# A change to a kernel

A Trainium2 kernel in Tile. Each change is traced through the code before it is run; then its result is given, and at the end why.

## The inputs

The reference program's inputs, by name, type and shape:

~~~text
x: float32 [1, 48, 48, 768]
L0_conv_qkv_w: float32 [768, 2304]
L0_conv_qkv_b: float32 [2304]
L0_conv_proj_w: float32 [768, 768]
L0_conv_proj_b: float32 [768]
L0_conv_rel_pos_h: float32 [95, 64]
L0_conv_rel_pos_w: float32 [95, 64]
L0_conv_ln1_g: float32 [768]
L0_conv_ln1_b: float32 [768]
L0_conv_ln2_g: float32 [768]
L0_conv_ln2_b: float32 [768]
L0_conv_mlp_w1: float32 [768, 3072]
L0_conv_mlp_b1: float32 [3072]
L0_conv_mlp_w2: float32 [3072, 768]
L0_conv_mlp_b2: float32 [768]
L1_conv_w1: float32 [2, 8, 96, 96]
L1_conv_b1: float32 [2, 8, 96]
L1_conv_w2: float32 [2, 8, 96, 96]
L1_conv_b2: float32 [2, 8, 96]
~~~

## The kernel

This version passes the check below. Parts that the changes do not touch are left out, as marked.

~~~python
from contextlib import ExitStack
from functools import partial
import concourse.bass as bass
import concourse.tile as tile
from concourse import mybir
from concourse.bass import ds, ts
from concourse._compat import with_exitstack
F32 = mybir.dt.float32
F32R = mybir.dt.float32r
I32 = mybir.dt.int32
AF = mybir.ActivationFunctionType
ALU = mybir.AluOpType
AX = mybir.AxisListType
PSUM = bass.MemoryType.PSUM
DRAM = bass.MemoryType.DRAM
P = 128
HW = 48
T = HW * HW
NT = T // P
C = 768
NC = C // P
HD = 64
SG = 768
FF = 4 * C
FCH = 256
TB = 768
G = 384
NB = 8
BS = C // NB
CH = C // 2
KW = HW // 2 + 1
LAM = 0.01
LOW = -3.0e38
BIG = 1.0e15
V_LN1G, V_LN1B, V_LN2G, V_LN2B, V_QB, V_KB, V_VB, V_B1 = 0, 6, 12, 18, 24, 30, 36, 42
V_N = V_B1 + FF // P
# ... lines 37 to 62 left out
):
    nc = tc.nc
    def balanced_copy(i, dst, src):
        if i % 2:
            nc.scalar.copy(dst, src)
        else:
            nc.vector.tensor_copy(dst, src)
    const = ctx.enter_context(tc.tile_pool(name="const", bufs=1))
    ident = const.tile([P, P], F32, name="ident")
    nc.sync.dma_start(out=ident, in_=c_ident)
    vec = const.tile([P, V_N], F32, name="vec")
    nc.sync.dma_start(out=vec, in_=vecs)
    eps = const.tile([P, 1], F32, name="eps")
    nc.vector.memset(eps, 1e-5)
    ones = const.tile([P, P], F32, name="ones")
    nc.vector.memset(ones, 1.0)
    def col(i):
        return vec[:, i : i + 1]
    dram = ctx.enter_context(tc.tile_pool(name="scratch", bufs=1, space=DRAM))
    z1 = [dram.tile([HW * 2 * KW, CH], F32, name=f"z1_{k}") for k in range(2)]
    z2 = [dram.tile([HW * 2 * KW, CH], F32, name=f"z2_{k}") for k in range(2)]
    q_d = [dram.tile([P, T], F32, name=f"q_d{i}") for i in range(NC)]
    k_d = [dram.tile([P, T], F32, name=f"k_d{i}") for i in range(NC)]
    v_d = dram.tile([T, C], F32, name="v_d")
    oT = dram.tile([C, T], F32, name="oT")
    big1 = ctx.enter_context(tc.tile_pool(name="big1", bufs=1))
    main = big1.tile([P, NT * C], F32, name="main")
    x1 = main.rearrange("p (t c) -> p t c", t=NT)
    shared = big1.tile([P, NC * TB + 9 * G], F32, name="shared")
    xt = shared[:, : NC * TB].rearrange("p (c t) -> p c t", c=NC)
    xs = shared[:, NC * TB :].rearrange("p (k c t) -> p k c t", k=3, c=3)
    def normalise(pool, src, hat=None):
        stats = pool.tile([P, 2, 6], F32, name="stats")
        for i in range(2):
            nc.vector.bn_stats(stats[:, i, :], src[:, ts(i, C // 2)])
        mv = pool.tile([P, 2], F32, name="mv")
        nc.vector.bn_aggr(mv, stats.rearrange("p a b -> p (a b)"))
        rstd = pool.tile([P, 1], F32, name="rstd")
        nc.scalar.activation(rstd, mv[:, 1:2], AF.Sqrt, bias=eps)
        nc.vector.reciprocal(rstd, rstd)
        if hat is None:
            hat = pool.tile([P, C], F32, name="hat", bufs=4)
        nc.vector.tensor_scalar(hat, src, mv[:, 0:1], rstd, ALU.subtract, ALU.mult)
        return hat
    def transposed(psum, hats, dst, g, gcol, bcol, tag):
        for c in range(NC):
            tp = psum.tile([P, G], F32, name="tp", tag=tag)
# ... lines 110 to 119 left out
    def left(eng, a11, a12, a21, a22, s):
        eng.tensor_tensor(s[0], a21, a22, ALU.add)
        eng.tensor_tensor(s[1], s[0], a11, ALU.subtract)
        eng.tensor_tensor(s[2], a12, s[1], ALU.subtract)
        eng.tensor_tensor(a21, a11, a21, ALU.subtract)
    def right(eng, b11, b12, b21, b22, t):
        eng.tensor_tensor(t[0], b12, b11, ALU.subtract)
        eng.tensor_tensor(t[1], b22, t[0], ALU.subtract)
        eng.tensor_tensor(t[2], b21, t[1], ALU.subtract)
        eng.tensor_tensor(b12, b22, b12, ALU.subtract)
    def sums_of_tokens(xt, xs):
        lo, hi = xt[:, 0:3], xt[:, 3:6]
        right(
            nc.vector, lo[:, :, :G], lo[:, :, G:], hi[:, :, :G], hi[:, :, G:],
            [xs[:, i] for i in range(3)],
        )
    def parts_of_tokens(xt, xs, at=slice(None)):
        blocks = [xt[:, ds(3 * i, 3), ts(j, G)] for i, j in ((0, 0), (1, 0), (0, 1), (1, 1))]
        return [a[:, :, at] for a in (*blocks, *(xs[:, i] for i in range(3)))]
    blocks = x.rearrange("(a h b w) c -> a b h w c", h=8, b=3, w=16)
    def by_rows(a):
        return a.rearrange("p (h b w) -> p b h w", h=8, b=3, w=16)
    def by_blocks(a):
        return a.rearrange("p (b h w) -> p b h w", h=8, b=3, w=16)
    with ExitStack() as flag_scope:
        flag_pool = flag_scope.enter_context(tc.tile_pool(name="flag", bufs=1))
        sums = flag_pool.tile([P, NC * (T // G)], F32, name="sums")
        inverse = flag_pool.tile([P, G], F32, name="inverse")
        nc.vector.memset(inverse, 0.0)
        col_parts = flag_pool.tile([P, 2 * T], F32, name="col_parts")
        col_hi, col_lo = (col_parts[:, ts(i, T)].bitcast(F32R) for i in range(2))
        pw = col_parts.rearrange("p (c f) -> p c f", c=NC)
        with ExitStack() as att:
            cst = att.enter_context(tc.tile_pool(name="att_const", bufs=1))
            relT = cst.tile([P, 2, 2, 112], F32, name="relT")
            select = cst.tile([P, 2, P], F32R, name="select")
            r_pool = att.enter_context(tc.tile_pool(name="att_r", bufs=2))
            b_pool = att.enter_context(tc.tile_pool(name="att_b", bufs=3))
            banks = {}
            def small_bank(name):
                return banks["small"].tile([P, G], F32, name=name, tag="small")
            copies = [0]
            def two_parts(hi, lo, src):
                both = shared[:, ds(3 * T + (copies[0] % 2) * G, G)]
                copies[0] += 1
                dims = {f"x{i}": k for i, k in enumerate(src.shape[1:])}
                names = " ".join(dims)
                both = both.rearrange(f"p ({names}) -> p {names}", **dims)
                nc.scalar.copy(both, src)
                nc.scalar.copy(hi, src)
                nc.vector.tensor_tensor(lo, both, hi.bitcast(F32), ALU.subtract)
            heads = {}
            def fetch_values(pr):
                nc.sync.dma_start(
                    out=heads[pr][2], in_=v_d[:, ts(pr, P)].rearrange("(k p) f -> p k f", p=P)
                )
            def fetch(pr, pool=None):
                if pool is None:
                    three = [shared[:, ts(i, T)] for i in range(3)]
                else:
                    three = [pool.tile([P, T], F32, name=name) for name in ("qT", "kT", "v")]
                qT, kT, v = three
                nc.sync.dma_start(out=qT, in_=q_d[pr])
                nc.sync.dma_start(out=kT, in_=k_d[pr])
                heads[pr] = qT, kT, v.rearrange("p (k f) -> p k f", k=NT)
            def columns(pr, i):
                qT = heads[pr][0].rearrange("p (c b h w) -> p b w c h", c=6, b=3, h=8)
                ps = small_bank("wp").rearrange("p (w c h) -> p w c h", w=8, h=8)
                for r in range(8):
                    w = 8 * i + r
                    for j in range(2):
                        nc.tensor.matmul(
                            ps[ts(j, 64), r], relT[:, j, 1, 47 - w : 111 - w],
                            qT[:, w // 16, w % 16], start=True, stop=True,
                        )
                hi, lo = (
                    a.rearrange("p (c b h w) -> p b w c h", c=6, b=3, h=8)[
                        :, i // 2, ds(8 * (i % 2), 8)
                    ]
                    for a in (col_hi, col_lo)
                )
                two_parts(hi, lo, ps)
            ready = {}
            def relative(pr, c):
                qT = heads[pr][0][:, ts(c, G)].rearrange("p (b h w) -> p h b w", b=3, h=8)
                hp = small_bank("hp")
                ps = hp.rearrange("p (b h w) -> p h b w", b=3, h=8)
                for r in range(8):
                    h = 8 * c + r
                    for j in range(2):
                        nc.tensor.matmul(
                            ps[ts(j, 64), r], relT[:, j, 0, 47 - h : 111 - h], qT[:, r],
                            start=True, stop=True,
                        )
                row_hi = r_pool.tile([P, G], F32R, name="row_hi")
                row_lo = r_pool.tile([P, G], F32R, name="row_lo")
                two_parts(row_hi, row_lo, hp)
                terms = b_pool.tile([P, 3, 3, G], F32R, name="terms")
                ready[pr, c] = terms
                for j in range(2):
                    for n, (row, column) in enumerate(((row_hi, col_hi), (row_lo, col_lo))):
                        for i in range(3):
                            rows = ds(64 * j + 16 * i, 16)
                            nc.sync.dma_start(
                                out=terms[ds(64 * j + 16 * n, 16), i].bitcast(F32),
                                in_=row[rows].bitcast(F32).unsqueeze(1).to_broadcast([16, 3, G]),
                            )
                            nc.sync.dma_start(
                                out=terms[ds(64 * j + 32 + 16 * n, 16), :, i].bitcast(F32),
                                in_=column[rows, ts(c, G)].bitcast(F32)
                                .unsqueeze(1).to_broadcast([16, 3, G]),
                            )
            def constants():
                nc.vector.memset(relT, 0.0)
                for j in range(2):
                    nc.sync.dma_start(out=relT[ts(j, 64), j], in_=rel)
                nc.vector.tensor_scalar(relT, relT, HD**0.5, None, ALU.mult)
                raw = shared[:, ds(3 * T + 2 * G, 2 * P)].rearrange("p (a k) -> p a k", a=2)
                for j in range(2):
                    nc.sync.dma_start(out=raw[ts(j, 64)], in_=c_select)
                nc.vector.tensor_copy(select, raw)
            def queries_keys_values(qkv):
                size = 0
                def view(*shape):
                    nonlocal size
                    n = 1
                    for k in shape:
                        n *= k
                    size += n
                    a = main[:, ds(size - n, n)]
                    if len(shape) == 2:
                        return a.rearrange("p (a b) -> p a b", b=shape[1])
                    return a.rearrange("p (a b c) -> p a b c", b=shape[1], c=shape[2])
                xt, xs = view(NC, TB), view(3, 3, G)
                pairs = [(view(NC, 2, P), view(3, 3, P)) for _ in range(2)]
                wpool = qkv.enter_context(tc.tile_pool(name="qkv_w", bufs=1))
                stage = qkv.enter_context(tc.tile_pool(name="qkv_out", bufs=7))
                upool = qkv.enter_context(tc.tile_pool(name="qkv_u", bufs=2))
                ln1 = qkv.enter_context(tc.tile_pool(name="ln1", bufs=3))
                psum = qkv.enter_context(tc.tile_pool(name="ps_qkv", bufs=1, space=PSUM))
                banks["small"] = qkv.enter_context(tc.tile_pool(name="ps_q", bufs=2, space=PSUM))
                wv = wpool.tile([P, NC, C], F32, name="wv")
                wvs = wpool.tile([P, 3, 3, CH], F32, name="wvs")
                def weights_of_values():
                    nc.sync.dma_start(
                        out=wv, in_=qkv_w[:, ds(2 * C, C)].rearrange("(c p) f -> p c f", p=P)
                    )
                    left(
                        nc.gpsimd, wv[:, 0:3, :CH], wv[:, 3:6, :CH], wv[:, 0:3, CH:], wv[:, 3:6, CH:],
                        [wvs[:, i] for i in range(3)],
                    )
                def weights_of(pr, slot):
                    w, ws = pairs[slot]
                    for i in range(2):
                        nc.sync.dma_start(
                            out=w[:, :, i],
                            in_=qkv_w[:, ds(i * C + pr * P, P)].rearrange("(c p) f -> p c f", p=P),
                        )
                    left(
                        nc.gpsimd, w[:, 0:3, 0], w[:, 3:6, 0], w[:, 0:3, 1], w[:, 3:6, 1],
                        [ws[:, i] for i in range(3)],
                    )
                    return w, ws
                arrived = {}
                def arrive(g):
                    x3 = b_pool.tile([P, 3, C], F32, name="x3", tag="terms")
                    for i in range(3):
                        nc.sync.dma_start(out=x3[:, i], in_=blocks[g, i])
                        normalise(ln1, x3[:, i], x3[:, i])
                    arrived[g] = x3
                def channels_first(g):
                    x3 = arrived[g]
                    for c0 in range(0, NC, 2):
                        tp = [psum.tile([P, G], F32, name=f"m{c0 % 4 + j}") for j in range(2)]
# ... lines 294 to 306 left out
                def seven(product):
                    bank = [psum.tile([P, G], F32, name=f"m{i}") for i in range(4)]
                    def made(i, k, first):
                        product(bank[i], k, first)
                        return bank[i]
                    m1 = upool.tile([P, G], F32, name="m1")
                    nc.scalar.copy(m1, made(0, 1, True))
                    u = upool.tile([P, G], F32, name="u")
                    nc.vector.tensor_tensor(u, made(1, 6, True), m1, ALU.add)
                    u7 = upool.tile([P, G], F32, name="u7")
# ... lines 317 to 321 left out
                def queries_and_keys(p, pr, slot):
                    w, ws = weights_of(pr, slot)
                    b11, b21, t3, b22, t1, t2, t4 = parts_of_tokens(xt, xs)
                    a11, a12, s3, a22 = (w[:, ds(3 * j, 3), i] for i in range(2) for j in range(2))
                    s1, s2, s4 = (ws[:, i] for i in range(3))
                    pairs_of = {
                        1: (a11, b11), 2: (a12, b21), 3: (s4, b22), 4: (a22, t4),
                        5: (s1, t1), 6: (s2, t2), 7: (s3, t3),
                    }
                    def product(bank, k, first):
                        a, b = pairs_of[k]
                        for c in range(3):
                            nc.tensor.matmul(
                                bank, a[:, c, :], b[:, c, :], start=(first and c == 0),
                                stop=(c == 2), skip_group_check=not first,
                            )
                    for i, j, bank, other in seven(product):
                        bias = col((V_QB, V_KB)[i - 1] + pr)
                        o = stage.tile([P, G], F32, name="o")
                        if other is None:
                            nc.scalar.activation(o, bank, AF.Identity, bias=bias)
                        else:
                            nc.vector.scalar_tensor_tensor(o, bank, bias, other, ALU.add, ALU.add)
                        nc.sync.dma_start(
                            out=(q_d, k_d)[i - 1][pr][:, ds(p * TB + (j - 1) * G, G)], in_=o
                        )
                def values(p, i):
                    b11, b21, t3, b22, t1, t2, t4 = parts_of_tokens(xt, xs, ts(i, P))
                    a11, a12, s3, a22 = (
                        wv[:, ds(3 * j, 3), ts(k, CH)] for k in range(2) for j in range(2)
                    )
                    s1, s2, s4 = (wvs[:, k] for k in range(3))
# ... lines 354 to 356 left out
                    }
                    def product(bank, k, first):
                        a, b = pairs_of[k]
                        for c in range(3):
                            nc.tensor.matmul(
                                bank, a[:, c, :], b[:, c, :], start=(first and c == 0),
                                stop=(c == 2), skip_group_check=not first,
                            )
                    for k, j, bank, other in seven(product):
                        o = stage.tile([P, G], F32, name="o")
                        if other is None:
                            nc.scalar.copy(o, bank)
                        else:
                            nc.vector.tensor_tensor(o, bank, other, ALU.add)
                        t = 6 * p + 3 * (j - 1) + i
                        nc.sync.dma_start(out=v_d[ts(t, P), ts(k - 1, CH)], in_=o)
# ... lines 373 to 390 left out
                                weights_of_values()
                            queries_and_keys(p, i, slot % 2)
                            slot += 1
                        if n == 1 and p < 2:
                            for g in (2 * p + 2, 2 * p + 3):
                                arrive(g)
                        if p == 2 and n == 0:
                            fetch(0)
                        elif p == 2 and n in (2, 3, 4):
                            for j in (0, 1):
                                columns(0, 2 * (n - 2) + j)
                        elif p == 2 and n in (5, 6, 7):
                            relative(0, n - 5)
                            if n == 6:
                                fetch_values(0)
            with tc.manual_schedule(engines={mybir.EngineType.PE}):
                with ExitStack() as qkv:
                    queries_keys_values(qkv)
                psum = att.enter_context(tc.tile_pool(name="ps_att", bufs=1, space=PSUM))
                banks["small"] = psum
                kv_b = att.enter_context(tc.tile_pool(name="att_kv_b", bufs=1))
                o_pool = att.enter_context(tc.tile_pool(name="att_o", bufs=2))
                kv = [None, kv_b]
                exps = main.rearrange("p (n j q) -> p n j q", n=18, j=2)
                RUN = 9
                def scores(pr, c, kt, p):
                    qT, kT = heads[pr][:2]
                    a, b = divmod(kt, 3)
                    sp = psum.tile([P, 2, 512], F32, name="sp", bufs=3)
                    for j in range(2):
                        at = slice(64 * j, 64 * j + 64)
                        nc.tensor.matmul(
                            sp[:, j, :G], kT[at, ts(kt, P)], qT[at, ts(c, G)],
                            start=True, stop=False,
                        )
                    for j in range(2):
                        at = slice(64 * j, 64 * j + 64)
                        nc.tensor.matmul(
                            sp[:, j, :G], select[at, a % 2], ready[pr, c][at, a // 2, b],
                            start=False, stop=True,
                        )
                    nc.scalar.activation(p, sp[:, :, :G], AF.Exp, scale=HD**-0.5)
                def products(op, v, kt0, ps, first):
                    for i in range(first, first + 3):
                        for j in range(2):
                            nc.tensor.matmul(
                                op[ts(j, 64)], v[:, kt0 + i, ts(j, 64)], ps[i][:, j, :],
                                start=(kt0 + i == 0), stop=(kt0 + i == NT - 1),
                            )
                def set_aside(op):
                    ot = o_pool.tile([P, G], F32, name="ot")
                    nc.scalar.copy(ot, op)
                    return ot
                def finish(pr, c, acc, ot):
                    den = small_bank("den")
                    for j in range(2):
                        nc.tensor.matmul(
                            den[ts(j, 64)], ones[:, 0:64], acc[:, j, :], start=True, stop=True
                        )
                    at = pr * (T // G) + c
                    rden = o_pool.tile([P, G], F32, name="rden", bufs=1)
                    nc.scalar.activation(
                        rden, den, AF.Identity, accum_out=sums[:, at : at + 1]
                    )
                    nc.vector.scalar_tensor_tensor(
                        ot, rden, col(V_VB + pr), ot, ALU.mult, ALU.add
                    )
                    nc.vector.reciprocal(rden, rden)
                    o = o_pool.tile([P, G], F32, name="o")
                    nc.vector.tensor_tensor(by_rows(o), by_blocks(ot), by_blocks(rden), ALU.mult)
                    nc.gpsimd.tensor_tensor(inverse, inverse, rden, ALU.add)
                    nc.sync.dma_start(out=oT[ts(pr, P), ts(c, G)], in_=o)
                runs = [(pr, c, u) for pr in range(NC) for c in range(T // G) for u in range(2)]
                waiting = done = op = acc = None
                for n, (pr, c, u) in enumerate(runs):
# ... lines 466 to 471 left out
                    if u == 0:
                        acc = o_pool.tile([P, 2, G], F32, name="acc")
                    made = []
                    for i in range(RUN):
# ... lines 476 to 478 left out
                        if kt:
                            nc.vector.tensor_tensor(acc, made[0] if kt == 1 else acc, p, ALU.add)
                        made.append(p)
                    small = []
                    if u and c < 3:
                        small.append(partial(relative, pr, c + 3))
                    if pr < NC - 1:
                        if (c, u) in ((3, 1), (4, 0), (4, 1)):
                            i = 2 * (2 * (c - 3) + u - 1)
                            small += [partial(columns, pr + 1, i), partial(columns, pr + 1, i + 1)]
                        if (c, u) == (5, 0):
                            small += [partial(relative, pr + 1, 0), partial(relative, pr + 1, 1)]
                        if (c, u) == (5, 1):
                            small.append(partial(relative, pr + 1, 2))
                    if u and done:
                        small.insert(1, partial(finish, *done))
                    for i in range(3):
                        if waiting and i:
                            products(*waiting, 3 * (i - 1))
                        if i < len(small):
                            small[i]()
                    if waiting:
                        products(*waiting, 6)
                        if u == 0:
                            done = (*runs[n - 1][:2], done_acc, set_aside(waiting[0]))
                    if u == 0:
                        op = psum.tile([P, G], F32, name="op")
# ... lines 506 to 511 left out
        ln2 = flag_scope.enter_context(tc.tile_pool(name="ln2", bufs=4))
        for i in range(4):
            ln2.tile([P, C], F32, name="hat")
        pj = flag_scope.enter_context(tc.tile_pool(name="proj", bufs=6))
        def residual(t):
            nc.sync.dma_start(out=x1[:, t, :], in_=x[ts(t, P), :])
            nc.gpsimd.tensor_tensor(x1[:, t, :], x1[:, t, :], pb, ALU.add)
        def outputs(t, og=None):
            if og is None:
                og = pj.tile([P, NC, P], F32, name="og")
            nc.sync.dma_start(out=og, in_=oT[:, ts(t, P)].rearrange("(c p) t -> p c t", p=P))
            return og
        def projected(psum, t, og):
            for k in range(2):
                pp = psum.tile([P, CH], F32, name="pp", tag="o")
                for c in range(NC):
                    nc.tensor.matmul(
                        pp, og[:, c, :], pw[:, c, ts(k, CH)], start=(c == 0), stop=(c == NC - 1)
                    )
                half = x1[:, t, ts(k, CH)]
                nc.vector.tensor_tensor(half, pp, half, ALU.add)
        EARLY = NT // 2
        with tc.tile_pool(name="ps_flag", bufs=1, space=PSUM) as psum, tc.tile_pool(
            name="ps_early", bufs=2, space=PSUM
        ) as psum_early, tc.manual_schedule(engines={mybir.EngineType.PE}):
            early = {t: outputs(t) for t in range(3)}
            pb = pj.tile([P, C], F32, name="pb", bufs=1)
            nc.sync.dma_start(out=pb, in_=proj_b[0, :].partition_broadcast(P))
            b2 = pj.tile([P, C], F32, name="b2_early", bufs=1)
# ... lines 541 to 543 left out
            total = flag_pool.tile([P, 2], F32, name="total")
            nc.vector.tensor_reduce(total[:, 0:1], sums, AX.X, ALU.add)
            nc.vector.tensor_reduce(total[:, 1:2], inverse, AX.X, ALU.add)
            within = flag_pool.tile([P, 2], F32, name="within")
            nc.vector.tensor_scalar(within, total, BIG, None, ALU.is_lt)
            both = flag_pool.tile([P, 1], F32, name="both")
            nc.vector.tensor_tensor(both, within[:, 0:1], within[:, 1:2], ALU.mult)
            for t in range(1, EARLY):
                if t == 2:
                    line = psum.tile([1, P], F32, name="line")
                    nc.tensor.transpose(line, both, ident)
                    all_f = flag_pool.tile([1, 1], F32, name="all_f")
                    nc.vector.tensor_reduce(all_f, line, AX.X, ALU.min)
                    all_i = flag_pool.tile([1, 1], I32, name="all_i")
# ... lines 558 to 564 left out
        with tc.If(safe < 1):
            with ExitStack() as att:
                xnT = main.rearrange("p (c t) -> p c t", c=NC)
                with tc.tile_pool(name="g_ln1", bufs=3) as ln1, tc.tile_pool(
                    name="g_ps_ln1", bufs=2, space=PSUM
                ) as psum:
                    for g in range(T // G):
                        hats = []
                        for i in range(3):
                            xi = ln1.tile([P, C], F32, name="g_xt")
                            nc.sync.dma_start(out=xi, in_=x[ts(3 * g + i, P), :])
                            hats.append(normalise(ln1, xi))
                        transposed(psum, hats, xnT, g, V_LN1G, V_LN1B, tag="m")
                psum = att.enter_context(tc.tile_pool(name="ps_gen", bufs=2, space=PSUM))
                cst = att.enter_context(tc.tile_pool(name="gen_const", bufs=1))
                w_pool = att.enter_context(tc.tile_pool(name="gen_w", bufs=1))
                q_pool = att.enter_context(tc.tile_pool(name="gen_q", bufs=1))
                p_pool = att.enter_context(tc.tile_pool(name="gen_p", bufs=2))
                s_pool = att.enter_context(tc.tile_pool(name="gen_s", bufs=2))
                relT = cst.tile([HD, 2, 112], F32, name="g_relT")
                nc.sync.dma_start(out=relT, in_=rel)
                kb = cst.tile([P, NC], F32, name="g_kb")
                nc.vector.tensor_scalar(kb, vec[:, V_KB : V_KB + NC], HD**-0.5, None, ALU.mult)
# ... lines 588 to 590 left out
                for pr in range(NC):
                    w3 = []
                    for n, name in enumerate(("g_wq", "g_wk", "g_wv")):
                        w = w_pool.tile([P, NC, P], F32, name=name)
                        nc.sync.dma_start(
                            out=w,
                            in_=qkv_w[:, ds(n * C + pr * P, P)].rearrange("(c p) f -> p c f", p=P),
                        )
                        w3.append(w)
                    wq, wk, wv = w3
                    vb = w_pool.tile([P, P], F32, name="g_vb")
                    nc.sync.dma_start(out=vb, in_=v_b[0, ts(pr, P)].partition_broadcast(P))
                    for g in range(T // G):
                        kp = psum.tile([P, G], F32, name="g_kp", tag="m")
# ... lines 605 to 615 left out
                        )
                    v = shared[:, ds(2 * T, T)].rearrange("p (k f) -> p k f", k=NT)
                    for g in range(T // G):
                        vp = psum.tile([P, 3, P], F32, name="g_vp", tag="m")
# ... lines 620 to 628 left out
                    for sg in range(T // SG):
                        q_aug = [
                            q_pool.tile([112, SG], F32, name=f"q_aug{j}", tag=f"q_aug{j}", bufs=2)
                            for j in range(2)
                        ]
                        for i in range(2):
                            qp = psum.tile([P, G], F32, name="qp", tag="m")
                            for c in range(NC):
                                nc.tensor.matmul(
                                    qp, wq[:, c, :], xnT[:, c, ds(sg * SG + i * G, G)],
                                    start=(c == 0), stop=(c == NC - 1),
                                )
# ... lines 641 to 648 left out
                        for i in range(2):
                            hp = psum.tile([P, G], F32, name="g_hp", tag="m")
                            for r in range(8):
                                h = sg * 16 + i * 8 + r
                                for j in range(2):
                                    nc.tensor.matmul(
                                        hp[ts(j, 64), ts(r, HW)],
                                        relT[:, 0, 47 - h : 111 - h],
                                        q_aug[j][0:64, ds((i * 8 + r) * HW, HW)],
                                        start=True, stop=True,
                                    )
                            nc.scalar.copy(q_aug[0][64:112, ts(i, G)], hp[0:48, :])
                            nc.vector.tensor_copy(q_aug[1][64:112, ts(i, G)], hp[64:112, :])
                        rwT = q_pool.tile([P, SG], F32, name="rwT")
                        q_by_w = [q.rearrange("p (h w) -> p w h", w=HW) for q in q_aug]
                        rwT_by_w = rwT.rearrange("p (h w) -> p w h", w=HW)
                        for i in range(2):
                            wp = psum.tile([P, 24, 16], F32, name="g_wp", tag="m")
                            for r in range(24):
                                w = i * 24 + r
                                for j in range(2):
                                    nc.tensor.matmul(
                                        wp[ts(j, 64), r, :],
                                        relT[:, 1, 47 - w : 111 - w],
                                        q_by_w[j][0:64, w, :],
                                        start=True, stop=True,
                                    )
                            balanced_copy(i, rwT_by_w[:, ts(i, 24), :], wp)
                        rw = q_pool.tile([P, SG // P, P], F32, name="rw")
                        for i in range(2):
                            rp = psum.tile([P, 3, P], F32, name="g_rp", tag="m")
# ... lines 680 to 682 left out
                        for j in range(2):
                            for qt in range(SG // P):
                                s = p_pool.tile([P, T], F32, name="s")
                                mx = s_pool.tile([P, T // G], F32, name="mx")
                                by_col = (
                                    rw[:, qt, ds(64 * j, HW)].unsqueeze(1).to_broadcast([P, 8, HW])
                                )
                                for g in range(T // G):
                                    sp = psum.tile([P, G], F32, name="g_sp", tag="s")
# ... lines 692 to 700 left out
                                nmx = s_pool.tile([P, 1], F32, name="nmx")
                                nc.vector.tensor_reduce(nmx, mx, AX.X, ALU.max, negate=True)
                                den = s_pool.tile([P, 1], F32, name="g_den")
                                nc.scalar.activation(s, s, AF.Exp, bias=nmx, accum_out=den)
                                rden = s_pool.tile([P, 1], F32, name="rden")
                                nc.vector.reciprocal(rden, den)
                                diag = s_pool.tile([P, P], F32, name="diag")
                                nc.gpsimd.tensor_scalar(diag, ident, rden, None, ALU.mult)
                                op = psum.tile([P, P], F32, name="g_op", tag="o")
                                for kg in range(NT // 3):
                                    tp = psum.tile([P, 3, P], F32, name="tpp", tag="t")
                                    for i in range(3):
                                        nc.tensor.transpose(tp[:, i, :], s[:, ts(3 * kg + i, P)], ident)
                                    pT = s_pool.tile([P, 3, P], F32, name="pT", bufs=4)
# ... lines 715 to 721 left out
                                bp = psum.tile([P, P], F32, name="bp", tag="m")
                                nc.tensor.matmul(bp, ones, diag, start=True, stop=True)
                                rows = slice(64 * j, 64 * j + 64)
                                bc = s_pool.tile([P, P], F32, name="bc")
                                nc.scalar.copy(bc[rows, :], bp[rows, :])
                                ot = s_pool.tile([P, P], F32, name="ot_g")
                                nc.vector.tensor_tensor(ot[rows, :], op[rows, :], bc[rows, :], ALU.mult)
                                nc.sync.dma_start(
                                    out=oT[ds(pr * P + 64 * j, 64), ds(sg * SG + qt * P, P)],
                                    in_=ot[rows, :],
                                )
            with tc.tile_pool(name="g_ps_proj", bufs=2, space=PSUM) as psum:
# ... lines 734 to 739 left out
        with tc.tile_pool(name="ps_proj", bufs=2, space=PSUM) as psum:
            hats = []
            for t in range(EARLY, NT):
                projected(psum, t, later[t] if t in later else outputs(t))
                n = t - EARLY
                if n < 6:
                    hats.append(normalise(ln2, x1[:, n, :]))
                    nc.gpsimd.tensor_tensor(x1[:, n, :], x1[:, n, :], b2, ALU.add)
                if n in (2, 5):
# ... lines 749 to 752 left out
    with ExitStack() as mlp:
        bias = mlp.enter_context(tc.tile_pool(name="mlp_const", bufs=1))
        b2 = bias.tile([P, C], F32, name="b2")
        nc.sync.dma_start(out=b2, in_=mlp_b2[0, :].partition_broadcast(P))
        rows_dft = bias.tile([P, 6, 2 * 2 * KW], F32, name="rows_dft")
        nc.sync.dma_start(out=rows_dft, in_=c_rows)
        psum = mlp.enter_context(tc.tile_pool(name="ps_mlp", bufs=1, space=PSUM))
        hpool = mlp.enter_context(tc.tile_pool(name="mlp_h", bufs=2))
        upool = mlp.enter_context(tc.tile_pool(name="mlp_u", bufs=2))
        wpool = mlp.enter_context(tc.tile_pool(name="mlp_w", bufs=2))
        n_f = FF // FCH
        kept = {}
        def hidden(p, n):
            w = wpool.tile([P, NC, FCH], F32, name="w1")
# ... lines 767 to 769 left out
            ws = wpool.tile([P, 3, 3, P], F32, name="w1s")
            a11, a12, a21, a22 = (w[:, ds(3 * j, 3), ts(i, P)] for i in range(2) for j in range(2))
            left(nc.gpsimd, a11, a12, a21, a22, [ws[:, i] for i in range(3)])
            v = wpool.tile([P, 2, C], F32, name="w2")
# ... lines 774 to 776 left out
            vs = wpool.tile([P, 3, CH], F32, name="w2s")
# ... lines 778 to 781 left out
            h = hpool.tile([P, 2, TB], F32, name="hT")
            hs = hpool.tile([P, 3, G], F32, name="hs", bufs=1)
            kept[p, n] = h, hs, v, vs
            bank = [psum.tile([P, G], F32, name=f"h{i}") for i in range(4)]
            def product(i, a, b, start):
                for c in range(3):
                    nc.tensor.matmul(
                        bank[i], a[:, c, :], b[:, c, :],
                        start=(start and c == 0), stop=(c == 2), skip_group_check=not start,
                    )
            def gelu(i, k, src):
                nc.scalar.activation(
                    h[:, i, ts(k, G)], src, AF.Gelu, bias=col(V_B1 + 2 * n + i)
                )
            def summed(src, other, name, bufs=2):
                t = upool.tile([P, G], F32, name=name, bufs=bufs)
                nc.vector.tensor_tensor(t, src, other, ALU.add)
                return t
            b11, b21, t3, b22, t1, t2, t4 = parts_of_tokens(xt, xs)
            s1, s2, s4 = (ws[:, i] for i in range(3))
            product(0, a11, b11, True)
            m1 = upool.tile([P, G], F32, name="m1")
            nc.scalar.copy(m1, bank[0])
            product(1, s2, t2, True)
            u = summed(bank[1], m1, "u")
            yield
            product(2, a21, t3, True)
            u7 = summed(bank[2], u, "u7")
            product(3, s1, t1, True)
            gelu(1, 1, summed(bank[3], u7, "c", 3))
            yield
            product(0, a12, b21, False)
            gelu(0, 0, bank[0])
            product(2, a22, t4, False)
            gelu(1, 0, summed(bank[2], u, "c", 3))
            product(3, s4, b22, False)
            gelu(0, 1, summed(bank[3], u, "c", 3))
            left(
                nc.vector, h[:, 0, :G], h[:, 1, :G], h[:, 0, G:], h[:, 1, G:],
# ... lines 821 to 824 left out
        def added(p, n, i):
            h, hs, v, vs = kept[p, n]
            bank = [psum.tile([P, CH], F32, name=f"o{k}") for k in range(4)]
            if n == 0:
                acc[i] = upool.tile([P, CH], F32, name=f"acc{i}", bufs=1)
            a11, a12, s3, a22 = (
                h[:, f, ds(k * G + i * P, P)] for f, k in ((0, 0), (1, 0), (0, 1), (1, 1))
            )
            s1, s2, s4 = (hs[:, k, ts(i, P)] for k in range(3))
# ... lines 834 to 839 left out
            def product(k, a, b, start, *into):
                nc.tensor.matmul(bank[k], a, b, start=start, stop=True, skip_group_check=not start)
                for dst in into:
                    nc.vector.tensor_tensor(dst, bank[k], dst, ALU.add)
            nc.tensor.matmul(bank[0], a11, b11, start=True, stop=True)
            if n == 0:
                nc.vector.tensor_copy(acc[i], bank[0])
            else:
                nc.vector.tensor_tensor(acc[i], bank[0], acc[i], ALU.add)
            product(1, s2, t2, True, acc[i])
            product(2, s3, t3, True, x22)
# ... lines 851 to 858 left out
        def rows_forward(p):
            for k in range(2):
                for g in (2 * p, 2 * p + 1):
                    for a, parts in enumerate(((0,), (1, 2), (3, 4), (5,))):
                        zp = psum.tile([2 * 2 * KW, CH], F32, name="zp", tag=f"o{a}")
# ... lines 864 to 868 left out
                        zt = upool.tile([2 * 2 * KW, CH], F32, name="zt", bufs=4)
# ... lines 870 to 872 left out
        def normalised(p, i):
            t = 6 * p + i
            hats[i] = hpool.tile([P, C], F32, name="hat2", bufs=6)
            normalise(upool, x1[:, t, :], hats[i])
            nc.gpsimd.tensor_tensor(x1[:, t, :], x1[:, t, :], b2, ALU.add)
        def turned():
            for j in range(2):
                for c in range(NC):
                    tp = psum.tile([P, G], F32, name="tp2", tag=f"h{c % 4}")
# ... lines 882 to 908 left out
    with ExitStack() as sp:
        psum = sp.enter_context(tc.tile_pool(name="ps_spec", bufs=2, space=PSUM))
        cst = sp.enter_context(tc.tile_pool(name="spec_const", bufs=1))
        zin = sp.enter_context(tc.tile_pool(name="spec_in", bufs=2))
        mid = sp.enter_context(tc.tile_pool(name="spec_mid", bufs=2))
        size = 0
        def view(rows, *shape):
            nonlocal size
            n = 1
            for k in shape:
                n *= k
            size += n
            names = "abc"[: len(shape)]
            dims = dict(zip(names, shape))
            return shared[:rows, ds(size - n, n)].rearrange(
                f"p ({' '.join(names)}) -> p {' '.join(names)}", **dims
            )
# ... lines 926 to 933 left out
        d1 = cst.tile([BS, 2, NB], F32, name="d1")
# ... lines 935 to 948 left out
        NBH = NB // 2
        class Unit:
            def __init__(self, half, k0):
                self.half, self.k0 = half, k0
                self.nk = min(4, KW - k0)
                self.n = self.nk * HW
                self.zz = []
            def load(self):
                self.zi = zin.tile([2 * HW, 4, CH], F32, name="zi", bufs=3)
                nc.sync.dma_start(
                    out=self.zi[:, : self.nk, :],
                    in_=z1_h[self.half][:, self.k0 : self.k0 + self.nk, :],
                )
            def columns(self, i):
                if i == 0:
                    self.xf = mid.tile([BS, NBH, 2, 4, HW], F32, name="xf")
                if i >= self.nk:
                    return
                fp = psum.tile([BS, NBH, 2, HW], F32, name="fp", tag="f")
                for b in range(NBH):
                    nc.tensor.matmul(
                        fp[:, b].rearrange("p t h -> p (t h)"), self.zi[:, i, ts(b, BS)], cols,
                        start=True, stop=True,
                    )
                balanced_copy(i, self.xf[:, :, :, i, :], fp)
            def first(self, i):
                if i == 0:
                    self.o1 = mid.tile([BS, NBH, 2, 4 * HW], F32, name="o1")
# ... lines 977 to 980 left out
                lp = psum.tile([BS, 2, 4 * HW], F32, name="lp", tag="l")
# ... lines 982 to 994 left out
            def second(self, i):
                k, b = 2 * (i // 2), 2 * (i % 2)
                if k >= self.nk:
                    return
                m = min(2, self.nk - k) * HW
                if b == 0:
                    self.zz.append(mid.tile([2 * HW, NBH, 2, BS], F32, name="zz", bufs=5))
                zz = self.zz[-1]
                at = NBH * self.half + b
                mp = psum.tile([2 * HW, 2, 2, BS], F32, name="mp2", tag="m")
                for e in range(2):
                    dst = mp[:m, e].rearrange("p t o -> p (t o)")
                    for t, w in enumerate((a2, a2i)):
                        nc.tensor.matmul(
                            dst, self.o1[:, b + e, t, ds(k * HW, m)],
                            w[:, at + e].rearrange("p t o -> p (t o)"),
                            start=(t == 0), stop=(t == 1),
# ... lines 1012 to 1014 left out
                cl = mid.tile([2 * HW, C // 2], F32, name="cl", bufs=3)
                nc.vector.tensor_scalar(cl[:m], flat, LAM, -LAM, ALU.min, ALU.max)
                nc.gpsimd.tensor_tensor(flat, flat, cl[:m], ALU.subtract)
            def back(self, i):
                k, t = 2 * (i // 2), i % 2
                if k >= self.nk:
                    return
                m = min(2, self.nk - k) * HW
                zz = self.zz[i // 2]
                if t == 0:
                    self.y = mid.tile([2 * HW, 2, CH], F32, name="y", bufs=3)
                yp = psum.tile([2 * HW, NBH, BS], F32, name="yp", tag="y")
# ... lines 1027 to 1036 left out
        def rows_back(half, g):
            zo = zin.tile([4 * KW, 4, CH], F32, name="zo", bufs=3)
# ... lines 1039 to 1042 left out
            for i in range(3):
                yt = mid.tile([P, CH], F32, name="yt", bufs=4)
                rp = psum.tile([P, CH], F32, name="rps", tag="f")
# ... lines 1046 to 1054 left out
        def pieces(gens):
            for gen in gens:
                yield from gen
# ... lines 1058 to 1072 left out
def _constants():
# ... lines 1074 to 1117 left out
    }
    return {name: np.ascontiguousarray(a, np.float32) for name, a in made.items()}
def _laid_out(x, given):
    import numpy as np
    w = {name: np.asarray(a) for name, a in given.items()}
    def columns(v):
        return v.reshape(-1, P).T
    vecs = np.concatenate(
        [
# ... lines 1127 to 1156 left out
    }
    return {name: np.ascontiguousarray(a) for name, a in arrays.items()}
def kernel(x, **given):
    import concourse.bacc as _bacc
# ... lines 1161 to 1165 left out
    for name, a in {**_laid_out(x, given), **_constants()}.items():
        arrays[f"in_{name}_dram"] = a
        args.append(
            nc.dram_tensor(
# ... lines 1170 to 1172 left out
    args.append(nc.dram_tensor("out_0_dram", (T, C), F32, kind="ExternalOutput").ap())
    with _tile.TileContext(nc) as tc:
        block_then_afno(tc, *args)
    r = _run(nc, [arrays], core_ids=[0])
    return r.results[0]["out_0_dram"].reshape(1, HW, HW, C)
~~~

## The check

Each version is built for the chip and then run in the instruction-level simulator with its race detector on. The run must end, and the outputs must be finite and agree with the reference within bounds. A version can fail by a data race, a semaphore race, a deadlock, NaN or inf, wrong values, a read of memory that it has not written, or a refusal by the build. The simulator fills memory that was never written with NaN and refuses most reads of bytes that still belong to an earlier tile. Tile gives a tile its slot at its first write; tiles of one tag take their slots in the order in which the code first writes them, while other ready work may be reordered; a deadlock over slots is found when the kernel is built. The race detector takes semaphore waits and drains, with what follows from them, as order. Queue order serves between TensorE's matmuls and transposes, except in the row-tile case below; on another engine it does not order a compute instruction's write after an earlier compute instruction's read, whatever the distance. It also counts as data races, when nothing orders them, two engines on one PSUM bank and 32-partition quadrant, reads included; two matmuls from different row tiles of one tiling mode into one bank and quadrant; and two Pool instructions in which different Q7 cores both read or both write the same 16 partitions, the cores being counted from each operand's start partition. A wait on an engine's compute instruction covers its earlier compute instructions. Most reads of SBUF or PSUM bytes last written under another tensor's name are refused, padding included.

## Change 1, to the kernel above

~~~diff
--- before.py
+++ after.py
@@ -189,7 +189,7 @@
                     w = 8 * i + r
                     for j in range(2):
                         nc.tensor.matmul(
-                            ps[ts(j, 64), r], relT[:, j, 1, 47 - w : 111 - w],
+                            ps[ds(64 * j, HW), r], relT[:, j, 1, 47 - w : 95 - w],
                             qT[:, w // 16, w % 16], start=True, stop=True,
                         )
                 hi, lo = (
@@ -208,7 +208,7 @@
                     h = 8 * c + r
                     for j in range(2):
                         nc.tensor.matmul(
-                            ps[ts(j, 64), r], relT[:, j, 0, 47 - h : 111 - h], qT[:, r],
+                            ps[ds(64 * j, HW), r], relT[:, j, 0, 47 - h : 95 - h], qT[:, r],
                             start=True, stop=True,
                         )
                 row_hi = r_pool.tile([P, G], F32R, name="row_hi")
~~~

### Trace

1. The diff, hunk by hunk.
   - Hunk 1, `columns`: the output goes from `ps[ts(j, 64), r]` to `ps[ds(64 * j, HW), r]`, and the stationary columns from `47 - w : 111 - w` to `47 - w : 95 - w`. It touches PSUM tile `wp` (tag `small`) and `relT`.
   - Hunk 2, `relative`: the same for `hp` (tag `small`), with `h` in place of `w`. Pools, tags and the reader `two_parts` keep their text.

2. Shapes and bounds. For w=0 the stationary slice is 47:95, for w=20 it is 27:75, and for w=47 it is 0:48. Each has 48 columns, inside the 112 of `relT`. The moving operand `qT[:, w // 16, w % 16]` is [128, 6, 8], which is 48 elements, and `ps[..., r]` also holds 6×8. Output starts are partitions 0 and 64, both legal column positions. Nothing here breaks an operand rule.

3. Are the kept rows the same? Output row m takes stationary column 47-w+m, before and after. Rows 0..47 and 64..111 therefore keep their values. The dropped rows are 48..63 and 112..127.

4. Do the PSUM flags fill the dropped rows? Each matmul has `start=True`. The Trainium skill's PSUM page says the bits act per 32-partition quadrant, while on the inactive partitions of a written quadrant the data is untouched. Rows 48..63 lie in quadrant 1 and rows 112..127 in quadrant 3. Their bits are set, but no bytes are placed there.

5. Which of these rows does the final consumer need? In `relative`, `rows = ds(64 * j + 16 * i, 16)` for i=0,1,2 gives 0..47 for j=0 and 64..111 for j=1. The DMAs into `terms` never fetch rows 48..63 or 112..127 of `row_hi`, `row_lo`, `col_hi` or `col_lo`. The score values would not depend on them, so wrong values do not follow.

6. Does anything read them earlier? In `columns`, `two_parts(hi, lo, ps)` is called with the whole `ps`, all 128 partitions. `nc.scalar.copy(both, src)` and `nc.scalar.copy(hi, src)` read that whole range. The slices for `hi` and `lo` cut only free dimensions and keep the 128 partitions. The read therefore includes rows 48..63 and 112..127 of `wp`.

7. Who wrote those bytes before the first such read? The first call is `columns(0, 0)` at p=2, n=2. `small_bank("wp")` draws from `ps_q`, opened with `bufs=2` beside `ps_qkv`. The printed users of tag `small` are `wp`, `hp` and `den`; `den` comes only in the attention phase. In the first trip r=0..7 writes free positions 48r..48r+47 at rows 0..47 and 64..111, covering 384 columns there and nothing in the other rows. The second call takes the other slot, with the same hole. The third, `columns(0, 2)`, reuses the first slot, whose hole was still filled by no one. The `m0`..`m3` tiles sit in a different live pool, and no earlier PSUM pool is printed, so these bytes have never been written. Left-out `channels_first` lines are not guessed at; the printed tile calls there use the `m` names.

8. Could the later calls be clean? `relative(0, 0)` passes all of `hp` to the same helper, again with the hole. After the switch to `ps_att`, `small` has one buffer. `finish` writes `den[ts(j, 64)]` over all 128 rows, and a later `hp` or `wp` in that slot covers only 96 of them. Its copy would read 32 rows still holding `den`, bytes of an earlier tile. This is the same kind of fault, met later.

9. Ordering. The matmuls for j=0 and j=1 use the full 128 contraction rows of `relT`, so there is a single row tile and TensorE order serves. The copies follow as before, the VectorE subtraction reads `both` and `hi` from SBUF, and no access is added. No new race appears, nor any new wait. No slot count changes, so space and deadlock are unaffected.

10. Weighing. The certain fault on every schedule is the first ScalarE copy in `two_parts` for `columns(0, 0)`, which reads 32 partitions of `wp` that nothing wrote. The fill there is NaN, so a check on values would also meet NaN on the way into `both` and `hi`. The cause is nevertheless the unwritten read, and the outputs themselves would not carry it. The forecast is a refusal for reading never-written memory, with stale `den` rows as the later fault of the same kind.

Verdict before the run: it reads memory that it has not written, or goes out of bounds (chance of passing: 4 in 100).

### Result

The version read memory that it had not written, or went out of bounds.

~~~text
RuntimeError: Attempt to read data for psum tensor wp_1504 (id: 121) accessed memory that's partially uninitialized
~~~

## Trying a fix

Steps 6 and 7 found it: psum tensor `wp_1504` is a `wp` tile, and "partially uninitialized" fits its 32 unwritten partitions. A repair must bound the helper's reads; doing so in `two_parts` also mends `hp` and step 8's stale rows, and keeps the 48-column matmuls.

~~~diff
--- before.py
+++ after.py
@@ -166,7 +166,11 @@
                 names = " ".join(dims)
                 both = both.rearrange(f"p ({names}) -> p {names}", **dims)
-                nc.scalar.copy(both, src)
-                nc.scalar.copy(hi, src)
-                nc.vector.tensor_tensor(lo, both, hi.bitcast(F32), ALU.subtract)
+                for j in range(2):
+                    used = ds(64 * j, HW)
+                    nc.scalar.copy(both[used], src[used])
+                    nc.scalar.copy(hi[used], src[used])
+                    nc.vector.tensor_tensor(
+                        lo[used], both[used], hi[used].bitcast(F32), ALU.subtract
+                    )
             heads = {}
             def fetch_values(pr):
~~~

Each copy and subtraction now covers partitions 0..47 or 64..111, exactly the rows that the matmuls write and the DMAs into `terms` fetch. The skipped rows of `both`, `row_hi`, `row_lo`, `col_hi` and `col_lo` have no printed reader before they are rewritten. Starts at 0 and 64 are legal, and no space is added. The remaining risk is the larger number of instructions, which can shift Tile's order, and a left-out reader; both look small. Chance of passing: 88 in 100.

The patched version passed the check.

The run confirms that bounding the reads in `two_parts` to 96 rows cures the fault for `wp` and `hp`; the patched version was not run on a chip. It adds no order beyond what the accesses need and keeps both narrowed matmuls. It gives up the single pass: a call now takes six instructions, not three. The try's "must" is too strong: writing the 32 rows before the copies read them would end the unwritten read too. That `col_parts` is rewritten before `projected` reads it as `pw` rests on a left-out load.

## Why change 1 failed

The deciding rule is the check's: bytes that a copy reads must have been written, whether or not a result needs them. Before the change, `ts(j, 64)` with 64 stationary columns filled every row that the copies took.

On a chip the copies would only carry stale values in the rows left out, since the DMAs into `terms` never fetch them, so only the checker objects.

The trace in hindsight. The forecast was right. Steps 6 and 7 decided it. The message settles the unwritten read, but it names no instruction, so the copy in `columns(0, 0)` as first reader comes from the trace. Step 7's finding that nothing had filled those rows also leans on left-out lines.

Step 8's later fault, `hp` or `wp` over stale `den` rows, was not met in a run. Before it, `relative(0, 3)` in `ps_att` would meet the hole, since `done` is still unset at c = 0. In the patched version a slot may still hold `den` values in those rows, but `two_parts` no longer reads them, so that fault is absent too.

To carry over. When a matmul's output is narrowed to fewer partitions, compare the rows written with the rows its evacuating copy reads, even if later consumers ignore the difference. With a fresh tile per call each one has the hole, so narrow the copy, and whatever reads its result, to the same rows, or write the other rows before the copy.
